# A change to a kernel

A Trainium2 kernel in raw Bass. Each change is traced through the code before it is run; then its result is given, and at the end why.

## The inputs

From the reference program:

~~~python
kernel_name = 'mk_prb_d1_jaxref_r8_d83dfd'
_drawn_inputs = setup_inputs
def setup_inputs(seed: int=0):
    np.random.seed(seed)
    _w = jnp.asarray
    def _L0_attn_setup():
        import jax, jax.numpy as jnp
        import numpy as np
        H = 32
        G = 8
        D = 128
        HID = 512
        THETA = 10000.0
        def _rope(x, pos):
            half = D // 2
            inv_freq = 1.0 / THETA ** (jnp.arange(0, half, dtype=jnp.float32) / half)
            ang = pos[:, None].astype(jnp.float32) * inv_freq[None, :]
            cos = jnp.cos(ang)[None, None]
            sin = jnp.sin(ang)[None, None]
            x1, x2 = (x[..., :half], x[..., half:])
            return jnp.concatenate([x1 * cos - x2 * sin, x1 * sin + x2 * cos], axis=-1)
        key = jax.random.key(seed)
        ks = jax.random.split(key, 9)
        s = 0.02
        return {'hidden_states': jax.random.normal(ks[0], (1, 256, HID), jnp.float32), 'Wq': jax.random.normal(ks[1], (HID, H * D), jnp.float32) * s, 'bq': jnp.zeros((H * D,), jnp.float32), 'Wk': jax.random.normal(ks[2], (HID, G * D), jnp.float32) * s, 'bk': jnp.zeros((G * D,), jnp.float32), 'Wv': jax.random.normal(ks[3], (HID, G * D), jnp.float32) * s, 'bv': jnp.zeros((G * D,), jnp.float32), 'Wo': jax.random.normal(ks[4], (H * D, HID), jnp.float32) * s, 'bo': jnp.zeros((HID,), jnp.float32)}
    _L0_attn_in = _L0_attn_setup()
    def _L0_ffn_setup():
        import jax, jax.numpy as jnp
        import numpy as np
        ALPHA = 32
        R = 16
        SCALING = ALPHA / R
        key = jax.random.key(seed)
        k1, k2, k3, k4 = jax.random.split(key, 4)
        B_, S, D = (4, 256, 512)
        H, r, O = (8, R, 512)
        x = jax.random.normal(k1, (B_, S, D), dtype=jnp.float32)
        A = jax.random.normal(k2, (H, r, D), dtype=jnp.float32) * 0.02
        Bm = jax.random.normal(k3, (H, O, r), dtype=jnp.float32) * 0.02
        Wr = jax.random.normal(k4, (H, D), dtype=jnp.float32) * 0.02
        br = jnp.zeros((H,), dtype=jnp.float32)
        return {'x': x, 'A': A, 'B': Bm, 'Wr': Wr, 'br': br}
    _L0_ffn_in = _L0_ffn_setup()
    _d = {'L0_attn_hidden_states': _L0_attn_in['hidden_states'], 'L0_attn_Wq': _L0_attn_in['Wq'], 'L0_attn_bq': _L0_attn_in['bq'], 'L0_attn_Wk': _L0_attn_in['Wk'], 'L0_attn_bk': _L0_attn_in['bk'], 'L0_attn_Wv': _L0_attn_in['Wv'], 'L0_attn_bv': _L0_attn_in['bv'], 'L0_attn_Wo': _L0_attn_in['Wo'], 'L0_attn_bo': _L0_attn_in['bo'], 'L0_ffn_A': _L0_ffn_in['A'], 'L0_ffn_B': _L0_ffn_in['B'], 'L0_ffn_Wr': _L0_ffn_in['Wr'], 'L0_ffn_br': _L0_ffn_in['br']}
    _x0 = _d['L0_attn_hidden_states']
    _d['L0_attn_hidden_states'] = jax.random.normal(jax.random.fold_in(jax.random.key(seed), 1), (1, 1024, 512), dtype=_x0.dtype)
    del _x0
    return _d
def setup_inputs(seed=0):
    import zlib
    import numpy as np
    out = dict(_drawn_inputs(seed))
    spreads = {'L0_attn_bq': (0.0, 0.8),
     'L0_attn_bk': (0.0, 0.8),
     'L0_attn_bv': (0.0, 0.1),
     'L0_attn_bo': (0.0, 0.1),
     'L0_ffn_br': (0.0, 0.1)}
    factors = {'L0_attn_Wq': 6.127, 'L0_attn_Wk': 5.973}
    for name, (base, spread) in spreads.items():
        noise = np.random.default_rng([zlib.crc32(name.encode()), seed]).standard_normal(out[name].shape)
        drawn = base * np.exp(spread * noise) if base else spread * noise
        out[name] = jnp.asarray(drawn.astype(out[name].dtype))
    for name, factor in factors.items():
        out[name] = (out[name] * factor).astype(out[name].dtype)
    return out
~~~

## The kernel

This version passes the check below. Parts that the changes do not touch are left out, as marked.

~~~python
from contextlib import ExitStack
import numpy as np
import concourse.bass as bass
from concourse import mybir
F32 = mybir.dt.float32
F32R = mybir.dt.float32r
ALU = mybir.AluOpType
ACT = mybir.ActivationFunctionType
AX = mybir.AxisListType
P = 128
S, HID = 1024, 512
H, G, D = 32, 8, 128
R = H // G
E, RANK = 8, 16
ER = E * RANK
KT = HID // P
NT = S // P
HALF = S // 2
BLOCKS = NT * (NT + 1) // 2
EPS = 1e-5
ROOT_SCALE = float(D) ** -0.25
FFN_SCALE = 2.0 * E
MASKED = -1e30
UNITS = 2 + R
K_UNIT, V_UNIT, Q_UNIT = 0, 1, 2
PAIR = 2
PASSES = G // PAIR
STEPS = PAIR * NT
PT_SLOTS = 3
X_TILES = 2
PRE_TURNS = NT + 1
V_TURN = 6
V_TURN_STEPS = (1, 5)
CTX_EARLY = 6
SWAP_FROM = 0
C_TAKE = 1
ROWS_BLOCK = 2
ACT_NORM = 4
SPLIT_UNITS = {2: (0, 1), 3: (2, 3), 4: (4, 5)}
SPLIT_WO = {4: 0, 5: 1, 6: 2, 7: 3}
def gap_job(ls, gap, final=False):
    gl, i = divmod(ls, NT)
    k, part = {(0, "A"): (0, 0), (0, "B"): (0, 1), (0, "C"): (1, 0),
               (1, "A"): (1, 1), (1, "B"): (2, 0), (1, "C"): (2, 1)}[i % 2, gap]
    c, unit = divmod(3 * (i // 2) + k, UNITS)
    job = (gl + c, 1 - c, unit)
    return None if final and job[0] >= PAIR else (job, part)
def ended_job(ls, gap, final=False):
    found = gap_job(ls, gap, final)
    return found[0] if found and found[1] == 1 else None
def v_turn(ls, final):
    gl, i = divmod(ls, NT)
    if i == V_TURN_STEPS[0]:
        job = (gl, 1)
    elif i == V_TURN_STEPS[1] and not (final and gl == PAIR - 1):
        job = (gl + 1, 0)
    else:
        return None
    return turn_local(ls, i, final) + 1, half_slot(*job), job
def job_index(it, gl, c, unit):
    return it * (2 * UNITS * PAIR) + 2 * UNITS * gl + UNITS * c + unit
def rope_index(it, gl, c, unit):
    return it * (2 * (UNITS - 1) * PAIR) + 2 * (UNITS - 1) * gl + (UNITS - 1) * c + max(0, unit - 1)
def staged(it, gl, c, unit):
    ahead = isinstance(it, int) and it == 0 and gl == 0 and c == 0
    return not ahead and staged_local(c, unit)
def staged_local(c, unit):
    return unit in (K_UNIT, Q_UNIT + 1)
def staged_index(it, gl, c, unit):
    half = [sum(staged_local(j, u) for u in range(UNITS)) for j in range(2)]
    before = sum(staged_local(c, u) for u in range(unit))
    return (it * PAIR + gl) * sum(half) + (half[0] if c else 0) + before - half[0]
def staged_job(it, ls, final):
    for gap in "AB":
        job = ended_job(ls, gap, final)
        if job and job[2] != V_UNIT and staged(it, *job):
            return job
    return None
def v_index(it, gl, c):
    return it * (2 * PAIR) + 2 * gl + c
def turn_local(ls, t, final):
    gl, i = divmod(ls, NT)
    in_final = final and gl == PAIR - 1
    return gl * (BLOCKS + 2) + i * (i + 1) // 2 + t + (i > V_TURN_STEPS[0]) + (i > V_TURN_STEPS[1] and not in_final)
def x_turn(n):
    return n + (n >= V_TURN)
def block_local(ls, t):
    gl, i = divmod(ls, NT)
    return gl * BLOCKS + i * (i + 1) // 2 + t
def half_slot(gl, c):
    return 2 if c else gl % 2
def late_heads(ls):
    i = ls % NT
    return (1, R - 1) if i >= ACT_NORM and i % 2 == 1 else (R - 1,)
def late_index(it, ls):
    return it * sum(len(late_heads(j)) for j in range(STEPS)) + sum(len(late_heads(j)) for j in range(ls))
def early_index(it, ls):
    return (it * sum(R - len(late_heads(j)) for j in range(STEPS))
            + sum(R - len(late_heads(j)) for j in range(ls)))
def has_rest(ls):
    return ls % NT >= NT // 2
def rest_index(it, ls):
    gl, i = divmod(ls, NT)
    return it * (STEPS // 2) + gl * (NT // 2) + i - NT // 2
def score_base(i):
    return P if i == NT // 2 else 0
def score_parts(i):
    half = NT // 2
    if i < half:
        return [(0, max(2, i + 1))]
    cut = half - (i == half)
    return [(0, cut), (cut, i + 1)]
def key_blocks(t, gl, first, end):
    half = NT // 2
    blocks = t.rearrange("p s (b t) -> p (s b) t", t=P)
    places = [half_slot(gl, j // half) * half + j % half for j in range(first, end)]
    step = places[1] - places[0]
    return blocks[:, places[0]:places[-1] + 1:step, :]
def build(nc, x, wq, wk, wv, wo, biases, bo, cos_t, sin_t, aw, b_t, br, out):
# ... lines 120 to 125 left out
    with ExitStack() as ctx:
        def sb(name, shape, dt=F32):
            return ctx.enter_context(nc.sbuf_tensor(name, shape, dt))
        def ps(name, shape):
            return ctx.enter_context(nc.psum_tensor(name, shape, F32))
        def sem(name):
            return ctx.enter_context(nc.semaphore(name))
# ... lines 133 to 139 left out
        qT_lo = sb("qT_lo", [P, R, S], F32R)
        w_hi = sb("w_hi", [P, UNITS, KT, D], F32R)
        w_lo = sb("w_lo", [P, UNITS, KT, D], F32R)
        wo_hi = sb("wo_hi", [P, 2, R, HID], F32R)
        wo_lo = sb("wo_lo", [P, 2, R, HID], F32R)
        w_stage = sb("w_stage", [P, 2, KT, D])
        wo_stage = sb("wo_stage", [P, 2, HID])
        cos_sb = sb("cos_sb", [P, S])
        sin_sb = sb("sin_sb", [P, S])
        acc = sb("acc", [P, NT, HID])
        probs = sb("probs", [P, R, S])
        pT_hi = sb("pT_hi", [P, PT_SLOTS, R * P], F32R)
# ... lines 152 to 156 left out
        ctx_lo = sb("ctx_lo", [P, R * P], F32R)
        bias_all = sb("bias_all", [P, G, UNITS])
        bias_now = sb("bias_now", [P, 2, UNITS])
        ident = sb("ident", [P, P])
        mask = sb("mask", [P, P])
        neg_max = sb("neg_max", [P, R])
        row_sum = sb("row_sum", [P, R])
        row_inv = sb("row_inv", [P, R])
        stats = sb("stats", [P, NT, 6])
        mean_var = sb("mean_var", [P, NT, 2])
        std = sb("std", [P, NT])
        rstd = sb("rstd", [P, NT])
        logits = sb("logits", [P, NT, E])
        br_sb = sb("br_sb", [P, E])
        gate_neg = sb("gate_neg", [P, NT])
        gate_sum = sb("gate_sum", [P, NT])
        gate_inv = sb("gate_inv", [P, NT])
        aw_sb = sb("aw_sb", [P, KT, ER + E])
        xn = probs[:, 0, :].rearrange("p (b d) -> p b d", b=2)
        xT_f = probs[:, 1, :].rearrange("p (b k t) -> p b k t", b=2, k=KT)
        low = probs[:, 2, :].rearrange("p (n e) -> p n e", e=ER)
        bo_sb = probs[:, 3, HID:2 * HID]
        lowT = w_stage.rearrange("p s n t -> p (s n) t")
        bt_sb = vT[:, :]
        score_ps = [ps("score0", [P, S]), ps("score1", [P, S])]
        turn_ps = [ps("turn0", [P, HID]), ps("turn1", [P, HID])]
        ctx_ps = ps("ctx", [P, HID])
        proj_ps = ps("proj", [P, HALF])
        ffn_ps = [ctx_ps[:, :], score_ps[0][:, HID:S], score_ps[1][:, HID:S]]
        x_loaded = [sem(f"x_loaded{c}") for c in range(NT // X_TILES)]
        aw_loaded, bias_loaded, br_loaded = sem("aw_loaded"), sem("bias_loaded"), sem("br_loaded")
        cos_loaded, sin_loaded = sem("cos_loaded"), sem("sin_loaded")
        bt_loaded, bo_loaded = sem("bt_loaded"), sem("bo_loaded")
        w_loaded = [sem("w_loaded0"), sem("w_loaded1")]
        wo_loaded = [sem("wo_loaded0"), sem("wo_loaded1")]
        out_stored = sem("out_stored")
        turned = sem("turned")
        scored = sem("scored")
        projected = sem("projected")
        block_summed = sem("block_summed")
        out_projected = sem("out_projected")
        gated_in = sem("gated_in")
        low_turned = sem("low_turned")
        ffn_out = sem("ffn_out")
        turn_hi = sem("turn_hi")
        exps = sem("exps")
        v_taken = sem("v_taken")
        straight_set = sem("straight_set")
        swapped = sem("swapped")
        ctx_hi_done = sem("ctx_hi_done")
        std_done = sem("std_done")
        xT_f_done = sem("xT_f_done")
        gate_exp = sem("gate_exp")
        lowT_done = sem("lowT_done")
        turn_lo = sem("turn_lo")
        masked = sem("masked")
        max_done = sem("max_done")
# ... lines 214 to 216 left out
        rest_done = sem("rest_done")
        cos_done = sem("cos_done")
        ctx_lo_done = sem("ctx_lo_done")
        acc_added = sem("acc_added")
# ... lines 221 to 233 left out
        def probs_sem(ls, h):
            return late_probs_done if h in late_heads(ls) else probs_done
        def job_ps(it, gl, c, unit):
            ahead = isinstance(it, int) and it == 0 and gl == 0 and c == 0
            return ctx_ps if ahead and unit % 2 == 1 else proj_ps
        def split_dst(gl, c, unit):
            if unit == K_UNIT:
                return kT_hi[:, half_slot(gl, c), :], kT_lo[:, half_slot(gl, c), :]
            h = unit - Q_UNIT
            return qT_hi[:, h, c * HALF:(c + 1) * HALF], qT_lo[:, h, c * HALF:(c + 1) * HALF]
        @block.sync
        def _(sp):
            def load_unit(g, u):
                view = w_v[min(u, Q_UNIT)]
                col = g * (R * D) + (u - Q_UNIT) * D if u >= Q_UNIT else g * D
                sp.dma_start(w_stage[:, u % 2], view[:, :, bass.ds(col, D)]).then_inc(w_loaded[u % 2], 16)
            def load_wo(g, h):
                sp.dma_start(wo_stage[:, h % 2, :], wo[bass.ds(g * (R * D) + h * D, D), :])\
                    .then_inc(wo_loaded[h % 2], 16)
            def load_x(c):
                tiles = slice(c * X_TILES, (c + 1) * X_TILES)
                sp.dma_start(acc[:, tiles, :], x_v[:, tiles, :]).then_inc(x_loaded[c], 16)
            load_x(0)
            load_x(1)
            load_unit(0, 0)
            load_unit(0, 1)
            load_x(2)
            load_x(3)
            load_wo(0, 0)
            load_wo(0, 1)
            for u in range(2, UNITS):
                sp.wait_ge(w_split, u - 1)
                load_unit(0, u)
            for h in range(2, R):
                sp.wait_ge(wo_split, h - 1)
                load_wo(0, h)
            sp.wait_ge(turned, V_TURN + 1)
            sp.dma_start(bt_sb, b_t).then_inc(bt_loaded, 16)
            sp.wait_ge(ffn_out, NT)
            def one_pass(it, final):
                for gl in range(PAIR):
                    if final and gl == PAIR - 1:
                        break
                    for u in range(UNITS):
                        sp.wait_ge(w_split, it * (UNITS * PAIR) + UNITS * (gl + 1) + u - 1)
                        load_unit(it * PAIR + gl + 1, u)
                    for h in range(R):
                        sp.wait_ge(wo_split, it * (R * PAIR) + R * (gl + 1) + h - 1)
                        load_wo(it * PAIR + gl + 1, h)
            with sp.Fori(0, PASSES - 1) as it:
                one_pass(it, False)
            one_pass(PASSES - 1, True)
            for i in range(NT):
                sp.wait_ge(acc_added, NT + (G - 1) * NT + i + 1)
                sp.dma_start(out_v[:, i, :], acc[:, i, :]).then_inc(out_stored, 16)
            sp.wait_ge(out_stored, 16 * NT)
        @block.gpsimd
        def _(pool):
            def split_unit(it, gl, u):
                n = it * (UNITS * PAIR) + UNITS * gl + u
                pool.wait_ge(w_hi_done, n + 1)
                pool.tensor_tensor(w_lo[:, u], w_stage[:, u % 2], w_hi[:, u].bitcast(F32),
                                   ALU.subtract).then_inc(w_split, 1)
            def split_wo(it, gl, h):
                n = it * (R * PAIR) + R * gl + h
                pool.wait_ge(wo_hi_done, n + 1)
                pool.tensor_tensor(wo_lo[:, gl % 2, h, :], wo_stage[:, h % 2, :],
                                   wo_hi[:, gl % 2, h, :].bitcast(F32), ALU.subtract).then_inc(wo_split, 1)
            def rope(it, gl, c, unit, cos=False, sin=True):
# ... lines 303 to 307 left out
                if cos:
                    pool.wait_ge(cos_done, n)
                    pool.tensor_tensor(straight[:, b], straight[:, b], cos_sb[:, c * HALF:(c + 1) * HALF],
                                       ALU.mult).then_inc(cos_done, 1)
                if sin:
                    pool.tensor_tensor(rot[:, b], rot[:, b], sin_sb[:, c * HALF:(c + 1) * HALF],
                                       ALU.mult).then_inc(sin_done, 1)
                pool.wait_ge(sin_done, n + 1)
                pool.wait_ge(cos_done, n + 1)
                pool.tensor_tensor(hi, straight[:, b], rot[:, b], ALU.add).then_inc(rope_hi, 1)
                pool.wait_ge(rope_hi, n + 1)
# ... lines 319 to 321 left out
            def set_biases(g, slot):
                pool.tensor_copy(bias_now[:, slot:slot + 1, :], bias_all[:, bass.ds(g, 1), :]).then_inc(biases_set, 1)
            pool.memset(ident[:], 0.0).then_inc(const_step, 1)
            pool.memset(mask[:], 0.0).then_inc(const_step, 1)
# ... lines 326 to 328 left out
            pool.affine_select(out=mask[:], in_=mask[:], compare_op=ALU.is_ge, fill=MASKED, base=0,
                               pattern=[[-1, P]], channel_multiplier=1).then_inc(consts_done, 1)
            pool.wait_ge(bias_loaded, 16)
            set_biases(0, 0)
            pool.wait_ge(bo_loaded, 16)
            def add_bo(n):
                pool.wait_ge(xn_done, n + 1)
                pool.tensor_tensor(acc[:, n, :], acc[:, n, :], bo_sb, ALU.add).then_inc(bo_added, 1)
            add_bo(0)
            split_unit(0, 0, 2)
            add_bo(1)
            split_unit(0, 0, 3)
            pool.wait_ge(cos_loaded, 16)
            pool.wait_ge(sin_loaded, 16)
            rope(0, 0, 0, K_UNIT, sin=False)
            split_unit(0, 0, 4)
# ... lines 345 to 355 left out
            def one_pass(it, final):
                for ls in range(STEPS):
                    gl, i = divmod(ls, NT)
                    in_final = final and gl == PAIR - 1
                    job = ended_job(ls, "C", final)
                    if job and job[2] != V_UNIT:
                        rope(it, *job)
                    if not in_final:
                        for u in SPLIT_UNITS.get(i, ()):
                            split_unit(it, gl + 1, u)
                        if i == 1:
                            set_biases(it * PAIR + gl + 1, (gl + 1) % 2)
                        if i in SPLIT_WO:
                            split_wo(it, gl + 1, SPLIT_WO[i])
                    if final and ls == STEPS - 1:
                        break
                    for gap in "AB":
                        job = ended_job(ls + 1, gap, final)
                        if job and job[2] != V_UNIT:
                            rope(it, *job, cos=(gap == "B"))
# ... lines 376 to 379 left out
        def _(act):
            def take_job(it, gl, c, unit, parts=(0, 1)):
# ... lines 382 to 389 left out
                b = rope_index(0, gl, c, unit) % 2
                if 0 in parts and not (isinstance(n, int) and n < 2):
                    act.wait_ge(roped, n - 1)
                if staged(it, gl, c, unit):
# ... lines 394 to 399 left out
            def swap_staged(it, gl, c, unit, part):
                if part == 0:
                    act.wait_ge(straight_set, staged_index(it, gl, c, unit) + 1)
                b = rope_index(0, gl, c, unit) % 2
                m = D // 2
                to, frm = (slice(0, m), slice(m, D)) if part == 0 else (slice(m, D), slice(0, m))
                act.activation(rot[to, b, :], straight[frm, b, :], ACT.Copy).then_inc(swapped, 1)
            def exp_head(it, ls, h):
                n = it * (STEPS * R) + ls * R + h
                w = (ls % NT + 1) * P
                act.wait_ge(max_done, n + 1)
                b = score_base(ls % NT)
                act.activation(probs[:, h, 0:w], score_ps[h % 2][:, b:b + w], ACT.Exp, bias=neg_max[:, h:h + 1],
                               accum_out=row_sum[:, h:h + 1]).then_inc(exps, 1)
            def v_turn_hi(it, u, slot):
                act.wait_ge(turned, it * (PAIR * (BLOCKS + 2)) + PRE_TURNS + u + 1)
                act.activation(v_hi[:, slot].rearrange("p b d -> p (b d)"), turn_ps[(PRE_TURNS + u) % 2][:, :],
                               ACT.Copy).then_inc(turn_hi, 1)
            def normalise(it, ls, h):
                n = it * (STEPS * R) + ls * R + h
                w = (ls % NT + 1) * P
                act.wait_ge(inv_done, n + 1)
                act.activation(probs[:, h, 0:w], probs[:, h, 0:w], ACT.Copy,
                               scale=row_inv[:, h:h + 1]).then_inc(probs_sem(ls, h), 1)
            act.dma_start(aw_sb[:], aw_v).then_inc(aw_loaded, 16)
            act.dma_start(bias_all[:], biases).then_inc(bias_loaded, 16)
            act.dma_start(br_sb[:], br.partition_broadcast(P)).then_inc(br_loaded, 16)
            act.dma_start(cos_sb[:], cos_t).then_inc(cos_loaded, 16)
            act.dma_start(sin_sb[:], sin_t).then_inc(sin_loaded, 16)
            act.dma_start(bo_sb, bo.partition_broadcast(P)).then_inc(bo_loaded, 16)
            def take_std(c):
                act.wait_ge(var_done, c + 1)
                tiles = slice(c * X_TILES, (c + 1) * X_TILES)
                act.activation(std[:, tiles], std[:, tiles], ACT.Sqrt).then_inc(std_done, 1)
            def take_x(n):
                u = x_turn(n)
                act.wait_ge(turned, u + 1)
                if n >= 2:
                    act.wait_ge(gated_in, n - 1)
                src = turn_ps[u % 2][:, :].rearrange("p (k t) -> p k t", k=KT)
                act.activation(xT_f[:, n % 2], src, ACT.Copy).then_inc(xT_f_done, 1)
                act.activation(xT_hi[:, :, n * P:(n + 1) * P], src, ACT.Copy).then_inc(turn_hi, 1)
            take_std(0)
            take_x(0)
            take_std(1)
            take_x(1)
            take_x(2)
            take_x(3)
            take_std(2)
            act.wait_ge(biases_set, 1)
            take_job(0, 0, 0, K_UNIT)
            take_x(4)
            take_job(0, 0, 0, V_UNIT)
            take_std(3)
            take_x(5)
            take_job(0, 0, 0, Q_UNIT)
            act.wait_ge(turned, V_TURN + 1)
            act.activation(v_hi[:, 0].rearrange("p b d -> p (b d)"), turn_ps[V_TURN % 2][:, :],
                           ACT.Copy).then_inc(turn_hi, 1)
            take_x(6)
            take_job(0, 0, 0, Q_UNIT + 1)
            take_x(7)
            take_job(0, 0, 0, Q_UNIT + 2)
            act.wait_ge(gate_step, 3)
            act.activation(logits[:], logits[:], ACT.Exp).then_inc(gate_exp, 1)
            take_job(0, 0, 0, Q_UNIT + 3)
            for b in range(2):
                act.wait_ge(low_turned, b + 1)
                act.activation(lowT[:, b * 4:(b + 1) * 4, :].rearrange("p n t -> p (n t)"), score_ps[b][:, HID:S],
                               ACT.Copy).then_inc(lowT_done, 1)
            for h in range(R):
                exp_head(0, 0, h)
# ... lines 472 to 474 left out
            def one_pass(it, final):
                for ls in range(STEPS):
                    gl, i = divmod(ls, NT)
                    in_final = final and gl == PAIR - 1
                    job = ended_job(ls, "C", final)
                    late_swap = staged_job(it, ls, final) if i > 0 else None
                    for t in range(i + 1):
                        u, p = turn_local(ls, t, final), block_local(ls, t)
                        act.wait_ge(turned, it * (PAIR * (BLOCKS + 2)) + PRE_TURNS + u + 1)
                        act.wait_ge(block_summed, it * (PAIR * BLOCKS) + p + 1)
                        act.activation(pT_hi[:, p % PT_SLOTS, :], turn_ps[(PRE_TURNS + u) % 2][:, :],
                                       ACT.Copy).then_inc(turn_hi, 1)
                        for part in range(2 if late_swap else 0):
                            if t == min(i, SWAP_FROM + part):
                                swap_staged(it, *late_swap, part)
                        if job and t == min(i, C_TAKE):
                            take_job(it, *job, parts=(0,))
                        if job and t == min(i, C_TAKE + 1) and job[2] != V_UNIT:
                            take_job(it, *job, parts=(1,))
                    v = v_turn(ls, final)
                    if v:
                        v_turn_hi(it, v[0], v[1])
                    act.wait_ge(block_summed, it * (PAIR * BLOCKS) + block_local(ls, i) + 1 + PT_SLOTS)
                    act.activation(ctx_hi[:], ctx_ps[:, :], ACT.Copy).then_inc(ctx_hi_done, 1)
                    if final and ls == STEPS - 1:
                        break
                    act_norm = (ls + 1) % NT >= ACT_NORM
                    late = 1 in late_heads(ls + 1)
                    a_job, b_job = ended_job(ls + 1, "A", final), ended_job(ls + 1, "B", final)
                    exp_head(it, ls + 1, 0)
                    exp_head(it, ls + 1, 1)
                    if act_norm:
                        normalise(it, ls + 1, 0)
                    if a_job:
                        take_job(it, *a_job)
                    exp_head(it, ls + 1, 2)
                    if act_norm and not late:
                        normalise(it, ls + 1, 1)
                    exp_head(it, ls + 1, 3)
                    if act_norm and late:
                        normalise(it, ls + 1, 1)
                    if b_job:
                        if b_job[2] == K_UNIT:
                            act.wait_ge(biases_set, it * PAIR + b_job[0] + 1)
                        take_job(it, *b_job)
                        if (ls + 1) % NT == 0:
                            for part in range(2):
                                swap_staged(it, *b_job, part)
# ... lines 523 to 526 left out
        def _(dve):
            def lo_part(out_lo, src_ps, hi):
                return dve.tensor_tensor(out_lo, src_ps, hi.bitcast(F32), ALU.subtract)
            def times_cos(it, gl, c, unit):
# ... lines 531 to 533 left out
                if not (isinstance(n, int) and n < 2):
                    dve.wait_ge(roped, n - 1)
                    dve.wait_ge(cos_done, n)
                dve.scalar_tensor_tensor(straight[:, b], job_ps(it, gl, c, unit)[:, :], bias_now[:, gl % 2, unit:unit + 1],
                                         cos_sb[:, c * HALF:(c + 1) * HALF], ALU.add, ALU.mult)\
                    .then_inc(cos_done, 1)
            def row_max(it, ls, h):
                n = it * (STEPS * R) + ls * R + h
                w = (ls % NT + 1) * P
                dve.wait_ge(scored, n + 1)
                o = score_ps[h % 2][:, score_base(ls % NT):score_base(ls % NT) + w]
                dve.tensor_tensor(o[:, w - P:w], o[:, w - P:w], mask[:], ALU.add).then_inc(masked, 1)
                dve.wait_ge(masked, n + 1)
                dve.tensor_reduce(neg_max[:, h:h + 1], o, AX.X, ALU.max, negate=True).then_inc(max_done, 1)
            def invert(it, ls, h):
                n = it * (STEPS * R) + ls * R + h
                dve.wait_ge(exps, n + 1)
                dve.reciprocal(row_inv[:, h:h + 1], row_sum[:, h:h + 1]).then_inc(inv_done, 1)
            def normalise(it, ls, h):
                n = it * (STEPS * R) + ls * R + h
                w = (ls % NT + 1) * P
                invert(it, ls, h)
                if ls % NT >= ACT_NORM and h < 2:
                    return
                dve.wait_ge(inv_done, n + 1)
                m = 2 * P if h == R - 1 and has_rest(ls) else w
                dve.tensor_scalar(probs[:, h, 0:m], probs[:, h, 0:m], row_inv[:, h:h + 1], None, ALU.mult)\
                    .then_inc(probs_sem(ls, h), 1)
                if m < w:
                    dve.tensor_scalar(probs[:, h, m:w], probs[:, h, m:w], row_inv[:, h:h + 1], None, ALU.mult)\
                        .then_inc(rest_done, 1)
            def score_part(it, ls, final):
# ... lines 566 to 568 left out
                dve.wait_ge(ctx_hi_done, it * STEPS + ls)
                lo_part(ctx_lo[:], ctx_ps[:, :], ctx_hi[:]).then_inc(ctx_lo_done, 1)
                if ls % NT >= CTX_EARLY:
                    row_max(it, ls, 1)
# ... lines 573 to 588 left out
            def unit_hi(it, gl, u):
                dve.wait_ge(w_loaded[u % 2], (it * (UNITS * PAIR // 2) + UNITS // 2 * gl + u // 2 + 1) * 16)
                dve.tensor_copy(w_hi[:, u], w_stage[:, u % 2]).then_inc(w_hi_done, 1)
            def rows_hi(it, gl, h):
                dve.wait_ge(wo_loaded[h % 2], (it * (R * PAIR // 2) + R // 2 * gl + h // 2 + 1) * 16)
                dve.tensor_copy(wo_hi[:, gl % 2, h, :], wo_stage[:, h % 2, :]).then_inc(wo_hi_done, 1)
# ... lines 595 to 605 left out
            def invert_std(c):
                cols = slice(c * X_TILES, (c + 1) * X_TILES)
                dve.wait_ge(std_done, c + 1)
                dve.reciprocal(rstd[:, cols], std[:, cols]).then_inc(rstd_done, 1)
                dve.wait_ge(rstd_done, c + 1)
            def normal_x(n):
                if n >= 2:
                    dve.wait_ge(turned, x_turn(n - 2) + 1)
                dve.tensor_scalar(xn[:, n % 2], acc[:, n, :], mean_var[:, n, 0:1], rstd[:, n:n + 1],
                                  ALU.subtract, ALU.mult).then_inc(xn_done, 1)
            def x_lo(n):
                u = x_turn(n)
                dve.wait_ge(turn_hi, u + 1)
                lo_part(xT_lo[:, :, n * P:(n + 1) * P],
                        turn_ps[u % 2][:, :].rearrange("p (k t) -> p k t", k=KT),
                        xT_hi[:, :, n * P:(n + 1) * P]).then_inc(turn_lo, 1)
            def take_low(n):
                dve.wait_ge(gated_in, n + 1)
                dve.tensor_copy(logits[:, n, :], score_ps[n % 2][:, ER:ER + E]).then_inc(low_read, 1)
                dve.tensor_copy(low[:, n, :], score_ps[n % 2][:, 0:ER]).then_inc(low_read, 1)
            def first_unit(u):
                unit_hi(0, 0, u)
                dve.wait_ge(w_hi_done, u + 1)
                dve.tensor_tensor(w_lo[:, u], w_stage[:, u % 2], w_hi[:, u].bitcast(F32),
                                  ALU.subtract).then_inc(w_split, 1)
            def first_rows(h):
                rows_hi(0, 0, h)
                dve.wait_ge(wo_hi_done, h + 1)
                dve.tensor_tensor(wo_lo[:, 0, h, :], wo_stage[:, h % 2, :], wo_hi[:, 0, h, :].bitcast(F32),
                                  ALU.subtract).then_inc(wo_split, 1)
            def first_rope(unit):
                times_cos(0, 0, 0, unit)
                b = rope_index(0, 0, 0, unit) % 2
                dve.tensor_tensor(rot[:, b], rot[:, b], sin_sb[:, 0:HALF], ALU.mult).then_inc(sin_done, 1)
            stats_of(0)
            invert_std(0)
# ... lines 642 to 659 left out
            unit_hi(0, 0, 2)
            dve.wait_ge(cos_loaded, 16)
            dve.wait_ge(sin_loaded, 16)
            dve.wait_ge(biases_set, 1)
            first_rope(K_UNIT)
            take_low(2)
            stats_of(3)
            x_lo(4)
            unit_hi(0, 0, 3)
            invert_std(3)
            normal_x(6)
            take_low(3)
            x_lo(5)
            first_rope(Q_UNIT)
            dve.wait_ge(turn_hi, V_TURN + 1)
            lo_part(v_lo[:, 0].rearrange("p b d -> p (b d)"), turn_ps[V_TURN % 2][:, :],
                    v_hi[:, 0].rearrange("p b d -> p (b d)")).then_inc(turn_lo, 1)
            unit_hi(0, 0, 4)
            normal_x(7)
            take_low(4)
            x_lo(6)
            first_rope(Q_UNIT + 1)
            unit_hi(0, 0, 5)
            take_low(5)
            x_lo(7)
            first_rows(0)
            first_rows(1)
            first_rope(Q_UNIT + 2)
            take_low(6)
            take_low(7)
            dve.wait_ge(low_read, 2 * NT)
            dve.wait_ge(br_loaded, 16)
            dve.tensor_tensor(logits[:], logits[:], br_sb[:, None, :].to_broadcast([P, NT, E]), ALU.add)\
                .then_inc(gate_step, 1)
            dve.wait_ge(gate_step, 1)
            dve.tensor_reduce(gate_neg[:], logits[:], AX.X, ALU.max).then_inc(gate_step, 1)
            dve.wait_ge(gate_step, 2)
            dve.tensor_tensor(logits[:], logits[:], gate_neg[:, :, None].to_broadcast([P, NT, E]), ALU.subtract)\
                .then_inc(gate_step, 1)
            dve.wait_ge(gate_exp, 1)
            dve.tensor_reduce(gate_sum[:], logits[:], AX.X, ALU.add).then_inc(gate_step, 1)
            dve.wait_ge(gate_step, 4)
            dve.reciprocal(gate_inv[:], gate_sum[:]).then_inc(gate_step, 1)
            dve.wait_ge(gate_step, 5)
            dve.tensor_scalar(gate_inv[:], gate_inv[:], FFN_SCALE, None, ALU.mult).then_inc(gate_step, 1)
            dve.wait_ge(gate_step, 6)
            dve.tensor_tensor(logits[:], logits[:], gate_inv[:, :, None].to_broadcast([P, NT, E]), ALU.mult)\
                .then_inc(gate_step, 1)
            dve.wait_ge(gate_step, 7)
            low_e = low.rearrange("p n (e r) -> p (n e) r", e=E)
            dve.tensor_tensor(low_e, low_e,
                              logits[:].rearrange("p n e -> p (n e)")[:, :, None].to_broadcast([P, NT * E, RANK]),
                              ALU.mult).then_inc(gate_step, 1)
            def add_ffn(n):
                dve.wait_ge(ffn_out, n + 1)
                dve.wait_ge(bo_added, n + 1)
                dve.tensor_tensor(acc[:, n, :], ffn_ps[n % 3], acc[:, n, :], ALU.add).then_inc(acc_added, 1)
            first_rope(Q_UNIT + 3)
            dve.wait_ge(consts_done, 2)
            row_max(0, 0, 0)
            add_ffn(0)
            add_ffn(1)
            row_max(0, 0, 1)
            normalise(0, 0, 0)
            normalise(0, 0, 1)
            add_ffn(2)
            add_ffn(3)
            row_max(0, 0, 2)
            add_ffn(4)
            add_ffn(5)
            row_max(0, 0, 3)
            normalise(0, 0, 2)
            add_ffn(6)
            add_ffn(7)
            normalise(0, 0, 3)
            first_rows(2)
            first_rows(3)
            def v_turn_lo(it, u, slot):
                dve.wait_ge(turn_hi, it * (PAIR * (BLOCKS + 2)) + PRE_TURNS + u + 1)
                lo_part(v_lo[:, slot].rearrange("p b d -> p (b d)"), turn_ps[(PRE_TURNS + u) % 2][:, :],
                        v_hi[:, slot].rearrange("p b d -> p (b d)")).then_inc(turn_lo, 1)
            def add_output(it, ls):
                i = ls % NT
                dve.wait_ge(out_projected, it * STEPS + ls + 1)
                dve.tensor_tensor(acc[:, i, :], ctx_ps[:, :], acc[:, i, :], ALU.add).then_inc(acc_added, 1)
            def staged_cos(it, gl, c, unit):
                n = rope_index(it, gl, c, unit)
                b = rope_index(0, gl, c, unit) % 2
                dve.wait_ge(swapped, (n + 1) * 2)
                dve.wait_ge(cos_done, n)
                dve.tensor_tensor(straight[:, b], straight[:, b], cos_sb[:, c * HALF:(c + 1) * HALF],
                                  ALU.mult).then_inc(cos_done, 1)
            def next_weights(it, ls, t):
                gl, i = divmod(ls, NT)
                for n, u in enumerate(SPLIT_UNITS.get(i, ())):
                    if t == (1, i)[n]:
                        dve.wait_ge(projected, job_index(it, gl, 1, u) + 1)
                        unit_hi(it, gl + 1, u)
                if i in SPLIT_WO and t == ROWS_BLOCK:
                    dve.wait_ge(out_projected, it * STEPS + ls)
                    rows_hi(it, gl + 1, SPLIT_WO[i])
            def one_pass(it, final):
                for ls in range(STEPS):
                    gl, i = divmod(ls, NT)
                    in_final = final and gl == PAIR - 1
                    job = ended_job(ls, "C", final)
                    cos_job = staged_job(it, ls, final) if ended_job(ls, "A", final) else None
                    for t in range(i + 1):
                        u, p = turn_local(ls, t, final), block_local(ls, t)
                        dve.wait_ge(turn_hi, it * (PAIR * (BLOCKS + 2)) + PRE_TURNS + u + 1)
                        lo_part(pT_lo[:, p % PT_SLOTS, :], turn_ps[(PRE_TURNS + u) % 2][:, :],
                                pT_hi[:, p % PT_SLOTS, :]).then_inc(turn_lo, 1)
                        if not in_final:
                            next_weights(it, ls, t)
                        if cos_job and t == 2:
                            staged_cos(it, *cos_job)
                        if job and t == min(i, C_TAKE + 2) and job[2] != V_UNIT:
                            times_cos(it, *job)
                    v = v_turn(ls, final)
                    if v:
                        v_turn_lo(it, v[0], v[1])
                    if final and ls == STEPS - 1:
                        dve.wait_ge(ctx_hi_done, it * STEPS + ls + 1)
                        lo_part(ctx_lo[:], ctx_ps[:, :], ctx_hi[:]).then_inc(ctx_lo_done, 1)
                    else:
                        score_part(it, ls + 1, final)
                    add_output(it, ls)
            with dve.Fori(0, PASSES - 1) as it:
                one_pass(it, False)
            one_pass(PASSES - 1, True)
        @block.tensor
        def _(pe):
            def output(gl, heads):
                for h in heads:
                    w_h, w_l = wo_hi[:, gl % 2, h, :], wo_lo[:, gl % 2, h, :]
                    c_h, c_l = ctx_hi[:, h * P:(h + 1) * P], ctx_lo[:, h * P:(h + 1) * P]
                    pe.matmul(ctx_ps[:, :], c_h, w_h, start=(h == 0), stop=False)
                    pe.matmul(ctx_ps[:, :], c_h, w_l, start=False, stop=False)
                    last = pe.matmul(ctx_ps[:, :], c_l, w_h, start=False, stop=(h == R - 1))
                return last
            def project(it, job, part):
                gl, c, unit = job
                if part == 0:
                    if isinstance(it, int) and it == 0 and gl == 0 and c == 0:
                        if unit == V_UNIT + 2:
                            pe.wait_ge(v_taken, 1)
                        elif unit >= 2:
                            pe.wait_ge(cos_done, max(1, unit - 2))
                    elif unit == V_UNIT + 1:
                        pe.wait_ge(v_taken, v_index(it, gl, c) + 1)
                    elif unit > 0 and staged(it, gl, c, unit - 1):
                        pe.wait_ge(straight_set, staged_index(it, gl, c, unit - 1) + 1)
                    else:
                        pe.wait_ge(cos_done, rope_index(it, gl, c, unit) + (unit == V_UNIT))
                    if c == 0:
                        pe.wait_ge(w_split, it * (UNITS * PAIR) + UNITS * gl + unit + 1)
                cols = slice(c * HALF, (c + 1) * HALF)
                o = job_ps(it, gl, c, unit)
                for k in (range(KT // 2) if part == 0 else range(KT // 2, KT)):
                    pe.matmul(o[:, :], w_hi[:, unit, k, :], xT_hi[:, k, cols], start=(k == 0), stop=False)
                    pe.matmul(o[:, :], w_hi[:, unit, k, :], xT_lo[:, k, cols], start=False, stop=False)
                    last = pe.matmul(o[:, :], w_lo[:, unit, k, :], xT_hi[:, k, cols],
                                     start=False, stop=(k == KT - 1))
                if part == 1:
                    last.then_inc(projected, 1)
            def fill(it, ls, gap, final=False):
                found = gap_job(ls, gap, final)
                if found:
                    project(it, *found)
            def score(it, ls, h):
                gl, i = divmod(ls, NT)
                n = it * (STEPS * R) + ls * R + h
                if not (isinstance(n, int) and n < 2):
                    pe.wait_ge(exps, n - 1)
                if i % (NT // 2) == 0:
                    pe.wait_ge(roped, rope_index(it, gl, i // (NT // 2), Q_UNIT + h) + 1)
                q_hi, q_lo = qT_hi[:, h, i * P:(i + 1) * P], qT_lo[:, h, i * P:(i + 1) * P]
                base = score_base(i)
                for first, last_block in score_parts(i):
                    m = (last_block - first) * P
                    o = score_ps[h % 2][:, base + first * P:base + first * P + m]
                    k_hi, k_lo = (key_blocks(t, gl, first, last_block) for t in (kT_hi, kT_lo))
                    pe.matmul(o, q_hi, k_hi, start=True, stop=False)
                    pe.matmul(o, q_hi, k_lo, start=False, stop=False)
                    last = pe.matmul(o, q_lo, k_hi, start=False, stop=True)
                last.then_inc(scored, 1)
            def turn_v(u):
                for b in range(HALF // P):
                    last = pe.transpose(turn_ps[u % 2][:, b * P:(b + 1) * P], vT[:, b * P:(b + 1) * P], ident[:])
                last.then_inc(turned, 1)
            pe.wait_ge(consts_done, 1)
            pe.wait_ge(aw_loaded, 16)
            def gate_in(n):
                pe.wait_ge(xT_f_done, n + 1)
                if n >= 2:
                    pe.wait_ge(low_read, 2 * (n - 1))
                for k in range(KT):
                    last = pe.matmul(score_ps[n % 2][:, 0:ER + E], xT_f[:, n % 2, k, :], aw_sb[:, k, :],
                                     start=(k == 0), stop=(k == KT - 1))
                last.then_inc(gated_in, 1)
            def turn_x(n):
                u = x_turn(n)
                pe.wait_ge(xn_done, n + 1)
                if u >= 2:
                    pe.wait_ge(turn_lo, u - 1)
                for k in range(KT):
                    last = pe.transpose(turn_ps[u % 2][:, k * P:(k + 1) * P], xn[:, n % 2, k * P:(k + 1) * P],
                                        ident[:])
                    if n == 0 and k < PT_SLOTS:
                        last.then_inc(block_summed, 1)
                last.then_inc(turned, 1)
            def first_job(unit):
                project(0, (0, 0, unit), 0)
                project(0, (0, 0, unit), 1)
# ... lines 874 to 878 left out
            turn_x(3)
            pe.wait_ge(turn_lo, 4)
            first_job(K_UNIT)
            gate_in(2)
            turn_x(4)
            first_job(V_UNIT)
            gate_in(3)
            turn_x(5)
            first_job(Q_UNIT)
            pe.wait_ge(v_taken, 1)
            pe.wait_ge(turn_lo, V_TURN - 1)
            turn_v(V_TURN)
            gate_in(4)
            turn_x(6)
            first_job(Q_UNIT + 1)
            gate_in(5)
            turn_x(7)
            gate_in(6)
            first_job(Q_UNIT + 2)
            gate_in(7)
            first_job(Q_UNIT + 3)
            pe.wait_ge(low_read, 2 * NT)
            score(0, 0, 0)
            score(0, 0, 1)
            pe.wait_ge(turn_lo, PRE_TURNS)
            fill(0, 0, "A")
            pe.wait_ge(gate_step, 8)
            for n in range(NT):
                last = pe.transpose(score_ps[n // 4][:, HID + n % 4 * P:HID + (n % 4 + 1) * P], low[:, n, :], ident[:])
                if n % 4 == 3:
                    last.then_inc(low_turned, 1)
            def ffn(n):
                if n == 0:
                    pe.wait_ge(bt_loaded, 16)
                    pe.wait_ge(lowT_done, 1)
                if n == 2:
                    pe.wait_ge(lowT_done, 2)
                if n >= 3:
                    pe.wait_ge(acc_added, n - 2)
                pe.matmul(ffn_ps[n % 3], lowT[:, n, :], bt_sb, start=True, stop=True).then_inc(ffn_out, 1)
            pe.wait_ge(cos_done, UNITS - 1)
            ffn(0)
            ffn(1)
            ffn(2)
            ffn(3)
            score(0, 0, 2)
            ffn(4)
            ffn(5)
            score(0, 0, 3)
            ffn(6)
            ffn(7)
            fill(0, 0, "B")
            def one_pass(it, final):
                for ls in range(STEPS):
                    gl, i = divmod(ls, NT)
                    in_final = final and gl == PAIR - 1
                    turns = it * (PAIR * (BLOCKS + 2)) + PRE_TURNS
                    def turn(t, heads=range(R)):
                        u = turn_local(ls, t, final)
                        if heads[0] == 0:
                            pe.wait_ge(turn_lo, turns + u - 1)
                        if t == 2 and has_rest(ls):
                            pe.wait_ge(rest_done, rest_index(it, ls) + 1)
                        for h in heads:
                            last = pe.transpose(turn_ps[(PRE_TURNS + u) % 2][:, h * P:(h + 1) * P],
                                                probs[:, h, t * P:(t + 1) * P], ident[:])
                        if heads[-1] == R - 1:
                            last.then_inc(turned, 1)
                    pe.wait_ge(probs_done, early_index(it, ls + 1))
                    early = [h for h in range(R) if h not in late_heads(ls)]
                    for t in range(min(i + 1, 2)):
                        turn(t, early)
                    pe.wait_ge(late_probs_done, late_index(it, ls + 1))
                    for t in range(min(i + 1, 2)):
                        turn(t, late_heads(ls))
                    fill(it, ls, "C", final)
                    last_step = final and ls == STEPS - 1
                    v = v_turn(ls, final)
                    for t in range(i + 1):
                        if t == i and v:
                            pe.wait_ge(v_taken, v_index(it, *v[2]) + 1)
                            pe.wait_ge(turn_lo, turns + v[0] - 1)
                            turn_v(PRE_TURNS + v[0])
                        if t == i and not last_step:
                            score(it, ls + 1, 0)
# ... lines 964 to 966 left out
                        if t == 0:
                            pe.wait_ge(acc_added, it * STEPS + NT + ls)
                        pe.wait_ge(turn_lo, turns + u + 1)
                        slot, b = half_slot(gl, t // (NT // 2)), t % (NT // 2)
                        pe.matmul(ctx_ps[:, :], v_hi[:, slot, b, :], pT_hi[:, p % PT_SLOTS, :],
                                  start=(t == 0), stop=False)
                        pe.matmul(ctx_ps[:, :], v_lo[:, slot, b, :], pT_hi[:, p % PT_SLOTS, :],
                                  start=False, stop=False)
                        last = pe.matmul(ctx_ps[:, :], v_hi[:, slot, b, :], pT_lo[:, p % PT_SLOTS, :],
# ... lines 976 to 995 left out
def rope_tables():
    half = D // 2
    inv = (1.0 / np.float32(10000.0) ** (np.arange(half, dtype=np.float32) / np.float32(half))).astype(np.float32)
    ang = (np.arange(S, dtype=np.float32)[None, :] * inv[:, None]).astype(np.float32).astype(np.float64)
    cos, sin = ((ROOT_SCALE * f(ang)).astype(np.float32) for f in (np.cos, np.sin))
    return np.concatenate([cos, cos]), np.concatenate([-sin, sin])
def kernel(**inputs):
# ... lines 1003 to 1008 left out
    cos_t, sin_t = rope_tables()
# ... lines 1010 to 1020 left out
    args = [nc.dram_tensor(k, v.shape, _mybir.dt.from_np(v.dtype), kind="ExternalInput").ap()
            for k, v in arrays.items()]
    out = nc.dram_tensor("out", (1, S, HID), _mybir.dt.float32, kind="ExternalOutput").ap()
# ... lines 1024 to 1027 left out
~~~

## The check

Each version is built for the chip and then run in the instruction-level simulator with its race detector on. The run must end, and the outputs must be finite and agree with the reference within bounds. A version can fail by a data race, a semaphore race, a deadlock, NaN or inf, wrong values, a read of memory that it has not written, or a refusal by the build. The simulator fills memory that was never written with NaN and refuses most reads of bytes that still belong to an earlier tile.

## Change 1, to the kernel above

~~~diff
--- before.py
+++ after.py
@@ -182,7 +182,7 @@
         turn_ps = [ps("turn0", [P, HID]), ps("turn1", [P, HID])]
         ctx_ps = ps("ctx", [P, HID])
         proj_ps = ps("proj", [P, HALF])
-        ffn_ps = [ctx_ps[:, :], score_ps[0][:, HID:S], score_ps[1][:, HID:S]]
+        ffn_ps = [score_ps[0][:, HID:S], score_ps[1][:, HID:S], ctx_ps[:, :]]
         x_loaded = [sem(f"x_loaded{c}") for c in range(NT // X_TILES)]
         aw_loaded, bias_loaded, br_loaded = sem("aw_loaded"), sem("bias_loaded"), sem("br_loaded")
         cos_loaded, sin_loaded = sem("cos_loaded"), sem("sin_loaded")
@@ -422,11 +422,6 @@
                 act.activation(probs[:, h, 0:w], probs[:, h, 0:w], ACT.Copy,
                                scale=row_inv[:, h:h + 1]).then_inc(probs_sem(ls, h), 1)
             act.dma_start(aw_sb[:], aw_v).then_inc(aw_loaded, 16)
-            act.dma_start(bias_all[:], biases).then_inc(bias_loaded, 16)
-            act.dma_start(br_sb[:], br.partition_broadcast(P)).then_inc(br_loaded, 16)
-            act.dma_start(cos_sb[:], cos_t).then_inc(cos_loaded, 16)
-            act.dma_start(sin_sb[:], sin_t).then_inc(sin_loaded, 16)
-            act.dma_start(bo_sb, bo.partition_broadcast(P)).then_inc(bo_loaded, 16)
             def take_std(c):
                 act.wait_ge(var_done, c + 1)
                 tiles = slice(c * X_TILES, (c + 1) * X_TILES)
@@ -440,6 +435,11 @@
                 act.activation(xT_f[:, n % 2], src, ACT.Copy).then_inc(xT_f_done, 1)
                 act.activation(xT_hi[:, :, n * P:(n + 1) * P], src, ACT.Copy).then_inc(turn_hi, 1)
             take_std(0)
+            act.dma_start(bias_all[:], biases).then_inc(bias_loaded, 16)
+            act.dma_start(br_sb[:], br.partition_broadcast(P)).then_inc(br_loaded, 16)
+            act.dma_start(cos_sb[:], cos_t).then_inc(cos_loaded, 16)
+            act.dma_start(sin_sb[:], sin_t).then_inc(sin_loaded, 16)
+            act.dma_start(bo_sb, bo.partition_broadcast(P)).then_inc(bo_loaded, 16)
             take_x(0)
             take_std(1)
             take_x(1)
@@ -683,8 +683,6 @@
             take_low(5)
             x_lo(7)
             first_rows(0)
-            first_rows(1)
-            first_rope(Q_UNIT + 2)
             take_low(6)
             take_low(7)
             dve.wait_ge(low_read, 2 * NT)
@@ -714,24 +712,25 @@
                 dve.wait_ge(ffn_out, n + 1)
                 dve.wait_ge(bo_added, n + 1)
                 dve.tensor_tensor(acc[:, n, :], ffn_ps[n % 3], acc[:, n, :], ALU.add).then_inc(acc_added, 1)
+            first_rope(Q_UNIT + 2)
             first_rope(Q_UNIT + 3)
             dve.wait_ge(consts_done, 2)
             row_max(0, 0, 0)
-            add_ffn(0)
-            add_ffn(1)
             row_max(0, 0, 1)
             normalise(0, 0, 0)
             normalise(0, 0, 1)
-            add_ffn(2)
+            for n in range(3):
+                add_ffn(n)
+            row_max(0, 0, 2)
             add_ffn(3)
-            row_max(0, 0, 2)
             add_ffn(4)
-            add_ffn(5)
             row_max(0, 0, 3)
             normalise(0, 0, 2)
+            add_ffn(5)
+            normalise(0, 0, 3)
             add_ffn(6)
             add_ffn(7)
-            normalise(0, 0, 3)
+            first_rows(1)
             first_rows(2)
             first_rows(3)
             def v_turn_lo(it, u, slot):
@@ -805,6 +804,8 @@
                             pe.wait_ge(v_taken, 1)
                         elif unit >= 2:
                             pe.wait_ge(cos_done, max(1, unit - 2))
+                    elif isinstance(it, int) and it == 0 and gl == 0 and unit == 0:
+                        pe.wait_ge(cos_done, UNITS - 2)
                     elif unit == V_UNIT + 1:
                         pe.wait_ge(v_taken, v_index(it, gl, c) + 1)
                     elif unit > 0 and staged(it, gl, c, unit - 1):
@@ -900,33 +901,31 @@
             pe.wait_ge(low_read, 2 * NT)
             score(0, 0, 0)
             score(0, 0, 1)
-            pe.wait_ge(turn_lo, PRE_TURNS)
-            fill(0, 0, "A")
             pe.wait_ge(gate_step, 8)
             for n in range(NT):
                 last = pe.transpose(score_ps[n // 4][:, HID + n % 4 * P:HID + (n % 4 + 1) * P], low[:, n, :], ident[:])
                 if n % 4 == 3:
                     last.then_inc(low_turned, 1)
+            pe.wait_ge(turn_lo, PRE_TURNS)
+            fill(0, 0, "A")
             def ffn(n):
                 if n == 0:
                     pe.wait_ge(bt_loaded, 16)
                     pe.wait_ge(lowT_done, 1)
+                if n == 1:
+                    pe.wait_ge(lowT_done, 2)
                 if n == 2:
-                    pe.wait_ge(lowT_done, 2)
+                    pe.wait_ge(cos_done, UNITS - 1)
                 if n >= 3:
                     pe.wait_ge(acc_added, n - 2)
                 pe.matmul(ffn_ps[n % 3], lowT[:, n, :], bt_sb, start=True, stop=True).then_inc(ffn_out, 1)
-            pe.wait_ge(cos_done, UNITS - 1)
-            ffn(0)
-            ffn(1)
-            ffn(2)
-            ffn(3)
+            for n in range(4):
+                ffn(n)
             score(0, 0, 2)
             ffn(4)
-            ffn(5)
             score(0, 0, 3)
-            ffn(6)
-            ffn(7)
+            for n in range(5, NT):
+                ffn(n)
             fill(0, 0, "B")
             def one_pass(it, final):
                 for ls in range(STEPS):
~~~

### Trace

1. The hunks in order.
 - `ffn_ps` is reordered: ffn 0, 3, 6 now target score0's upper bank; 1, 4, 7 score1's upper bank; 2, 5 `ctx_ps`.
 - ACT queue: the five DMAs for bias, br, cos, sin and bo move behind `take_std(0)`.
 - DVE: `first_rows(1)` and `first_rope(Q_UNIT + 2)` leave the place after `first_rows(0)`. The rope now comes after the gate chain. The rows come after `add_ffn(7)`. The `row_max`/`add_ffn`/`normalise` order changes.
 - PE `project`: unit 0 of (it 0, gl 0) as a plain int waits `cos_done` for 4 instead of 5.
 - PE start: `fill(0, 0, "A")` and its `turn_lo` wait move after the transposes of `low`. The `lowT_done` and `cos_done` waits move into `ffn`, and ffn 5 moves behind `score(0, 0, 3)`.

2. `ffn_ps` banks. One [P, 512] F32 output is 2 KiB, one bank.
 - ffn(0) overwrites `score_ps[0][:, HID:S]`, which ACT copies to `lowT` with b = 0. `pe.wait_ge(lowT_done, 1)` orders that.
 - ffn(1) overwrites score1's upper bank, read with b = 1, and `if n == 1: pe.wait_ge(lowT_done, 2)` orders it. `lowT[:, n]` for n = 0..3 comes from b = 0, and n ≥ 4 follows in PE order behind the wait for 2.
 - ffn(2) overwrites `ctx_ps`, last used by first jobs with odd units 1, 3, 5. `V_UNIT` was released by `v_taken`, and unit 5 has rope index 4, so `cos_done` 5 covers its cosine read. UNITS - 1 = 5 matches.
 - ffn(n ≥ 3) reuses the bank of n - 3 after `acc_added` n - 2, which is the add of n - 3. The reordering is consistent.

3. Score lower banks. `score(0, 0, h)` for ls 0 writes columns 0..255, bank 0 of each score tensor. ffn uses bank 1 of the same tensors. The Trainium skill's PSUM page makes collision a matter of bank and quadrant, and these banks differ.

4. Does moving the ACT DMAs starve anyone? `take_std(0)` waits `var_done` 1. DVE's `stats_of(0)` is partly left out, but its input is x tiles 0 and 1, loaded by SP with `load_x(0)`. Pool waits `bias_loaded` and `bo_loaded` later, and nothing printed in the x statistics needs those five loads. `bo_sb` is `probs[:, 3, 512:1024]`, which no early writer touches. Nothing printed turns this into a cycle.

5. `fill(0, 0, "A")` is `gap_job(0, "A")`: k = 0, part 0, job (0, 1, 0). It writes `proj_ps`, whose last earlier user is unit 4 (even units use `proj_ps`), rope index 3. Its cosine read is the fourth `cos_done` increment, so 4 is the right count if DVE alone makes the first five.
 - Pool's `rope` calls in the prologue print `sin=False` with `cos` false, so they add nothing to it.
 - `rope` and `times_cos` are partly left out; whether the ACT reads of `proj_ps` precede the increment is not printed.

6. `first_rope(Q_UNIT + 2)` delayed: who needs it before the gate chain? `first_job(Q_UNIT + 2)`, unit 4, waits `cos_done` 2. Unit 5 waits `cos_done` 3: K, Q, Q+1, all still earlier on DVE. ACT's `take_job` for unit 4 waits `roped` n - 1 = 2 and the one for unit 5 waits 3. The gate chain waits `gate_exp`, which ACT issues after `take_job(Q_UNIT + 2)`, itself not dependent on DVE's fourth cosine by any printed line. PE then waits `gate_step` 8, reachable before the rope. That move closes without a cycle.

7. `first_rows(1)` delayed: who counts `wo_split`? `first_rows(h)` copies `wo_stage[:, h % 2]`, then increments `wo_split`. On SP, in program order:
 - `load_wo(0, 0)` and `load_wo(0, 1)` have no wait.
 - The loop `for h in range(2, R): sp.wait_ge(wo_split, h - 1); load_wo(0, h)`: h = 2 needs 1, h = 3 needs 2.
 - Only then `sp.wait_ge(turned, V_TURN + 1)` and `sp.dma_start(bt_sb, b_t).then_inc(bt_loaded, 16)`.
 After the change, DVE reaches `wo_split` = 1 with `first_rows(0)`, and the second increment is `first_rows(1)`, placed after `add_ffn(7)`.

8. Can DVE reach `add_ffn(7)` while SP sits at `wo_split` 2? `add_ffn(0)` waits `ffn_out` 1. That increment belongs to PE's ffn(0), which first executes `pe.wait_ge(bt_loaded, 16)`. `bt_loaded` is incremented only by the SP DMA of step 7, behind the wait for `wo_split` 2. The circle is:
 - SP waits `wo_split` ≥ 2, from DVE `first_rows(1)`.
 - DVE is stopped in `add_ffn(0)` at `ffn_out` ≥ 1, from PE ffn(0).
 - PE is stopped at `bt_loaded` ≥ 16, from SP.

9. Could some other increment of `wo_split` open it? The other printed source is Pool's `split_wo`. Its printed calls sit in `one_pass` with gl + 1, waiting `wo_hi_done` n + 1 with n = 4 or more, while DVE has made only one `wo_hi_done`. Pool's prologue lines 345 to 355 are left out. However, DVE's `first_rows` performs the subtraction for all four heads itself. SP's in-loop wait for g = 1, h = 0 is `R * 1 - 1` = 3 and so expects four prologue increments in total. Even a Pool call for head 1 would wait `wo_hi_done` 2, whose increment for head 1 is in `first_rows(1)`. The circle stays closed.

10. Before the change the second increment came directly after the first, ahead of every `ffn_out` wait, so SP could pass. The new order is what creates the dependence; no timing changes it, since each engine's waits are taken in program order.

11. Remaining places, briefly.
 - ffn 0..3 before `score(0, 0, 2)`: ffn(3) needs `acc_added` 1, which DVE would give after `normalise(0, 0, 1)`, before `row_max(0, 0, 2)`.
 - ffn(4) needs 2, and `row_max(0, 0, 3)` follows `add_ffn(4)`, whose ffn(4) PE issues before `score(0, 0, 3)`.
 - ffn(5) needs `acc_added` 3, reached.
 These orders are compatible, though they lie beyond the stop.

12. Weighing. The printed accesses before the stop show no unordered pair: the low transposes, the lowT copies and the scores keep their waits. The `bt_loaded` circle is met on every schedule, in the prologue, before any output is stored. The forecast is that the run stops with SP, DVE and PE waiting on one another.

Verdict before the run: it deadlocks (chance of passing: 3 in 100).

### Result

The version deadlocked.

~~~text
DeadlockException: Deadlock detected!
simulate(): machine quiescent with 9 timeline(s) still parked — deadlock:
  Core 0: PE waits for SP, SP waits for PL, PL waits for ACT, ACT waits for DVE, DVE waits for PE.
  The program has branches, so an instruction said to be still to come may never run.
  Core 0: PE is stuck at I-5022 (EventSemaphore, just before kernel.py:921): bt_loaded (Sem109) is 0 and must be >= 16. SP I-73 (DMACopy, kernel.py:271) would add 16, but comes 1 instruction after I-71, where SP is stuck.
  Core 0: SP is stuck at I-71 (DMACopy, kernel.py:251): wo_split (Sem156) is 1 and must be >= 2. PL I-485 (TensorTensor, kernel.py:300) would add 1, but comes 58 instructions after I-357, where PL is stuck; 14 more instructions would add to it.
  Core 0: PL is stuck at I-357 (EventSemaphore, just before kernel.py:310): swapped (Sem128) is 10 and must be >= 12. ACT I-1000 (Activation, kernel.py:406) would add 1, but comes 4 instructions after I-993, where ACT is stuck; 69 more instructions would add to it.
  Core 0: ACT is stuck at I-993 (Activation, kernel.py:412): max_done (Sem136) is 2 and must be >= 3. DVE I-2759 (TensorReduce, kernel.py:547) would add 1, but comes 7 instructions after I-2748, where DVE is stuck; 125 more instructions would add to it.
  Core 0: DVE is stuck at I-2748 (EventSemaphore, just before kernel.py:714): ffn_out (Sem123) is 0 and must be >= 1. PE I-5023 (Matmult, kernel.py:921) would add 1, but comes 1 instruction after I-5022, where PE is stuck; 7 mor
~~~

## Trying a fix

Steps 7 and 8 found this: SP holds at wo_split 1 of 2, PE at bt_loaded 0 of 16, DVE at ffn_out 0 of 1. Moving first_rows(1) is the trigger. Hoisting the bt_sb load above SP's head loop breaks the circle and keeps that move.

~~~diff
--- before.py
+++ after.py
@@ -265,9 +265,9 @@
                 sp.wait_ge(w_split, u - 1)
                 load_unit(0, u)
+            sp.wait_ge(turned, V_TURN + 1)
+            sp.dma_start(bt_sb, b_t).then_inc(bt_loaded, 16)
             for h in range(2, R):
                 sp.wait_ge(wo_split, h - 1)
                 load_wo(0, h)
-            sp.wait_ge(turned, V_TURN + 1)
-            sp.dma_start(bt_sb, b_t).then_inc(bt_loaded, 16)
             sp.wait_ge(ffn_out, NT)
             def one_pass(it, final):
~~~

The bt_sb load still follows turned 7, so turn_v has finished reading vT, and reaching that count needs no later wo load. ffn(0) can then run, DVE passes the adds, and first_rows(1) releases head 3. Counts and staging slots stay the same. The printed acc_added, scored and exps waits close without a circle. The remaining risk is a hidden race at the new cos_done count of 4 or in left-out prologue lines. Chance of passing: 89 in 100.

The patched version passed the check.

The run confirms that the three engines get past the circle and finish with agreeing outputs; the patched version was not run on a chip. The patch cures the fault and keeps the move of `first_rows(1)`. The hoisted wait adds no new dependence to `load_wo(0, 2)`, which waits for `first_rows(0)`: that call already follows DVE's wait for `turn_hi` at V_TURN + 1, hence `turned`. By the printed waits, placing `first_rows(1)` before `add_ffn(0)` would also serve (not run), but takes back part of the change.

## Why change 1 failed

The rule is the code's own: each engine takes its waits in program order, so a load queued behind a wait depends on that wait's producer, even when it uses none of the data. Before the change `first_rows(1)` stood ahead of every `ffn_out` wait on DVE, which let SP pass. A chip would hang too: the Trainium skill's page "Debugging Trainium Hangs" lists unsatisfiable semaphore waits as a cause (not run).

The trace in hindsight. The forecast before the first run was right, and steps 7 and 8 decided it by the real cause.

Two statements are false.
- Step 1: "The `lowT_done` and `cos_done` waits move into `ffn`". Only `cos_done` moves in; both `lowT_done` waits were already there, and the wait for 2 goes from n = 2 to n = 1.
- Step 9: SP's wait "is `R * 1 - 1` = 3 and so expects four prologue increments in total". A wait for 3 needs three; h = 1 is the one that needs 4.

Step 5 says of Pool's prologue `rope` calls that they have `cos` false and add nothing to `cos_done`, though only one is printed. The message stops Pool just before line 310, the multiply under `if cos:`, at `swapped` ≥ 12, which fits rope index 5, the first job of the second half. A left-out call therefore likely has `cos` true, but its increment would be the sixth, so the counts of 4 and 5 stand, and the patched version passed with them. Step 9 reasoned around the left-out Pool lines, and the message bears it out. It draws SP's link to Pool's I-485, but counts 15 instructions in all that would still add to `wo_split`. These fit the three remaining `first_rows` calls on DVE and twelve `split_wo` calls in Pool's two copies of `one_pass` (eight in the loop body and four in the final pass), which leaves none for the Pool prologue. The needed increment is thus still DVE's `first_rows(1)`, and the circle of three holds inside the longer ring that the message prints.

To carry over. When a producer call is moved later on one engine, list every wait on its semaphore, then everything queued behind that wait on the waiting engine, and check that nothing the producer now waits for depends on it. Here an unrelated load, `bt_sb`, stood behind the `wo_split` wait.
